# A change to a kernel

A Trainium2 kernel in raw Bass. Each change is traced through the code before it is run; then its result is given, and at the end why.

## The inputs

From the reference program:

~~~python
kernel_name = 'mk_sandwich_d2_jaxref_r8_893c63'
~~~

The reference program's inputs, by name, type and shape:

~~~text
L0_attn_x: float32 [4, 512, 256]
L0_attn_A_log: float32 [256, 16]
L0_attn_D: float32 [256]
L0_attn_W_xproj: float32 [96, 256]
L0_attn_W_dt: float32 [256, 64]
L0_attn_b_dt: float32 [256]
L0_ffn_gamma: float32 [256]
L0_ffn_beta: float32 [256]
L0_ffn_weight: float32 [256, 256]
L0_ffn_bias: float32 [256]
L0_ffn_alpha: float32 [256]
L1_attn_W_delta: float32 [256, 128]
L1_attn_W_dt: float32 [128, 256]
L1_attn_b_dt: float32 [256]
L1_attn_W_B: float32 [256, 16]
L1_attn_W_C: float32 [256, 16]
L1_attn_A_log: float32 [256, 16]
L1_attn_D: float32 [256]
L1_ffn_gate_w: float32 [16, 256]
L1_ffn_w1: float32 [16, 176, 256]
L1_ffn_w2: float32 [16, 256, 176]
L1_ffn_w3: float32 [16, 176, 256]
L1_ffn_sw1: float32 [352, 256]
L1_ffn_sw2: float32 [256, 352]
L1_ffn_sw3: float32 [352, 256]
~~~

## The kernel

This version passes the check below. Parts that the changes do not touch are left out, as marked.

~~~python
import concourse.bass as bass
from concourse import mybir
from contextlib import ExitStack
F32 = mybir.dt.float32
BF16 = mybir.dt.bfloat16
U32 = mybir.dt.uint32
ALU = mybir.AluOpType
ACT = mybir.ActivationFunctionType
AX = mybir.AxisListType
P = 128
D = 256
H = D // P
BATCH, SEQ = 4, 512
T = BATCH * SEQ
C = T // P
CQ = 4
Q = C // CQ
N = 16
# ... lines 19 to 24 left out
EPS = 1e-5
STEPS = BATCH * N
STATE_RING, ABAR_RING, CREP_RING, V_RING, B_RING = 4, 4, 4, 4, 2
PAIR = 2 * N
# ... lines 29 to 36 left out
def sandwich_kernel(nc, x, eye, a_log, d_skip, w_in, w_dt, b_dt, gamma, beta, weight, bias, alpha,
                    gate_wt, upper, counts, w13, w2, w2s, row_id, c_rows, x_sorted, y_tok, out):
    ctx = ExitStack()
    with ctx:
        def sb(name, shape, dt=F32):
            return ctx.enter_context(nc.sbuf_tensor(name, shape, dt))
        def sem(name):
            return ctx.enter_context(nc.semaphore(name))
        X = sb("residual", [P, C, D])
        tok_a = sb("tok_a", [P, C, D])
        feat_a = sb("feat_a", [P, H, T])
        arena = sb("arena", [P, 3 * H * T // 1])
        dtT = arena[:, 0:H * T].rearrange("p (h t) -> p h t", h=H)
# ... lines 50 to 58 left out
        bcT = rings[0:2 * N, ring_end:ring_end + T]
        v_ring = rings[:, ring_end:ring_end + V_RING * CQ * D].rearrange("p (r c d) -> p r c d", r=V_RING, c=CQ)
        dtpT = rings[:, ring_end + T:ring_end + 2 * T]
        bc_rows = [dtpT[RANK[0]:RANK[0] + 2 * N, :], bcT]
# ... lines 63 to 69 left out
        b_tok = sb("b_tok", [P, C, N])
        ident_bf = sb("ident_bf", [P, P], BF16)
        a_sb = [sb(f"a_sb{l}", [P, H, N]) for l in range(2)]
        dskip_sb = [sb(f"dskip_sb{l}", [P, H]) for l in range(2)]
        win_sb = [sb(f"win_sb{l}", [P, H, RANK[l] + 2 * N]) for l in range(2)]
        wdt_sb = [sb(f"wdt_sb{l}", [RANK[l], D]) for l in range(2)]
        bdt_sb = [sb(f"bdt_sb{l}", [P, H]) for l in range(2)]
        gamma_sb, beta_sb, bias_sb, alpha_sb = (sb(f"{n}_sb", [P, H]) for n in ("gamma", "beta", "bias", "alpha"))
# ... lines 78 to 126 left out
        y_k = [tok_a, w13_sb[:, 0].rearrange("p e i -> p (e i)")[:, 0:C * D].rearrange("p (c d) -> p c d", c=C)]
        st6 = sb("st6", [P, C, 6])
        mom, mom_y, mom_r = (sb(n, [P, C, 2]) for n in ("mom", "mom_y", "mom_r"))
        std = sb("std", [P, C])
        rstd, shift = sb("rstd", [P, C]), sb("shift", [P, C])
        std_y, std_r, rstd_y, rstd_r, minus_rstd = (sb(n, [P, C]) for n in ("std_y", "std_r", "rstd_y", "rstd_r", "minus_rstd"))
# ... lines 133 to 150 left out
        both = [ctx.enter_context(nc.psum_tensor(f"both{i}", [P, H * SEQ], F32)) for i in range(B_RING)]
        bank = [both[i // H][:, i % H * SEQ:(i % H + 1) * SEQ] for i in range(H * B_RING)]
# ... lines 153 to 166 left out
        var_ready, std_ready = sem("var_ready"), sem("std_ready")
        scale_ready = sem("scale_ready")
        norm_ready = sem("norm_ready")
        tr_ready, tr_copied = sem("tr_ready"), sem("tr_copied")
        d_ready = sem("d_ready")
# ... lines 172 to 178 stand in the diff
        pre_ready, pre_used = sem("pre_ready"), sem("pre_used")
        exp_ready, w_ready, err_ready, ln_ready = (
            sem(n) for n in ("exp_ready", "w_ready", "err_ready", "ln_ready"))
        dt_ready, u_ready, u0_ready, edge_ready = sem("dt_ready"), sem("u_ready"), sem("u0_ready"), sem("edge_ready")
        half_scanned, half_ready = sem("half_scanned"), sem("half_ready")
        a_exp_ready, a_ready = sem("a_exp_ready"), sem("a_ready")
        bc_copied, btok_ready, btok_copied = sem("bc_copied"), sem("btok_ready"), sem("btok_copied")
# ... lines 186 to 207 left out
                             "tgT_copied", "ty_ready", "ty_copied"))
        y_loaded = [[sem(f"y_loaded{k}{q}") for q in range(Q)] for k in range(2)]
        rows_added = sem("rows_added")
        weights_ready, mix_ready, mixed = sem("weights_ready"), sem("mix_ready"), sem("mixed")
# ... lines 212 to 223 stand in the diff
        combine = [("gates", 1), ("gates", 2), ("m_add", 0), ("m_stat", 0), ("m_norm", 0), ("m_stat", 1), ("m_norm", 1),
                   ("m_out", 0), ("m_stat", 2), ("m_norm", 2), ("m_out", 1), ("m_stat", 3), ("m_norm", 3),
                   ("m_stat", 4), ("m_norm", 4), ("m_out", 2), ("m_out", 3), ("m_out", 4)]
        mix_part = [slice(0, CQ), slice(CQ, 2 * CQ), slice(2 * CQ, 3 * CQ), slice(3 * CQ, 3 * CQ + 2), slice(3 * CQ + 2, C)]
# ... lines 228 to 231 left out
        def norm_of(name):
            return {"y_add": (tok_a, tok_a, y_normed), "f_norm": (tok_a, X, g_normed),
                    "x_norm": (tok_a, X, x_normed), "m_norm": (f_moe, f_moe, m_normed)}[name]
        def f_out(c):
            return f_bank[c // CQ % 2][c % CQ // 2][:, c % 2 * D:(c % 2 + 1) * D]
        def moments(name, l):
            return ((mom_y, std_y, rstd_y) if name[0] == "y" and l == 1 else (mom_r, std_r, rstd_r) if name[0] == "r" else
                    (mom, std, rstd))
        block = ctx.enter_context(nc.Block())
        @block.sync
        def _(sp):
            def load_x(q):
                g = slice(q * CQ, (q + 1) * CQ)
                sp.dma_start(X[:, g, :], x.rearrange("(c p) d -> p c d", p=P)[:, g, :]).then_inc(ld_x[q], 16)
            def load_ssm(l):
                sp.dma_start(win_sb[l][:, :, :], w_in[l].rearrange("(h p) r -> p h r", p=P)).then_inc(ld_win[l], 16)
                sp.dma_start(wdt_sb[l][:, :], w_dt[l]).then_inc(ld_dt[l], 16)
                sp.dma_start(bdt_sb[l][:, :], b_dt[l]).then_inc(ld_dt[l], 16)
# ... lines 250 to 256 left out
            for dst, src in ((gamma_sb, gamma), (beta_sb, beta), (bias_sb, bias), (alpha_sb, alpha)):
# ... lines 258 to 267 left out
            def store_c(l):
                for q in range(Q):
                    t = slice(q * SEQ, (q + 1) * SEQ)
                    sp.wait_ge(bc_copied if l else proj_copied, q + 1)
                    sp.dma_start(c_rows[l][:, t], bc_rows[l][N:2 * N, t]).then_inc(c_stored[q], 16)
# ... lines 273 to 288 left out
            for s in range(STEPS):
                load_c(1, s)
                if s == 0:
                    sp.wait_ge(dt_ready, 2 * BATCH * H)
# ... lines 293 to 312 left out
            for c in range(0, C, 2):
                sp.wait_ge(out_ready, c // 2 + 1)
                sp.dma_start(out.rearrange("(c p) d -> p c d", p=P)[:, c:c + 2, :], X[:, c:c + 2, :]).then_inc(stored, 16)
            sp.wait_ge(stored, 16 * C // 2)
        @block.vector
        def _(dve):
            steps = [0]
            norms = [0]
            stat_of = {}
            def done(ins, times=1):
                steps[0] += times
                return ins.then_inc(dve_done, 1)
            def settle():
                dve.wait_ge(dve_done, steps[0])
            def stat(src, q, ready=None, count=0, each=1, into=mom):
# ... lines 328 to 332 left out
                settle()
# ... lines 334 to 337 left out
                stat_of[q] = norms[0]
            def x_of(c):
                return X[:, c, :]
            def scale(name, q):
                g = mix_part[q] if name == "m_norm" else slice(q * CQ, (q + 1) * CQ)
                dve.wait_ge(std_ready, stat_of[q])
                done(dve.reciprocal(rstd[:, g], std[:, g]))
                settle()
                if name != "x_norm" or use_act(q):
# ... lines 347 to 355 stand in the diff
                settle()
                done(dve.tensor_tensor(kept[:, :], kept[:, :], shift[:, :], ALU.add))
                settle()
                done(dve.scalar_tensor_tensor(kept[:, :], kept[:, :], -1.0, mean_in[:, :], ALU.mult, ALU.subtract))
            def x_scales(q):
                g = slice(q * CQ, (q + 1) * CQ)
                dve.wait_ge(std_ready, stat_of[q])
                dve.reciprocal(x_scale[:, g], std[:, g]).then_inc(x_scaled, 1)
            def softmax():
                done(dve.tensor_copy(weights, top8[:, :, 0:2]))
                settle()
                done(dve.tensor_tensor(gates[:, :, :], gates[:, :, :], top8[:, :, 0:1].to_broadcast([P, C, E + 2]), ALU.subtract))
                settle()
                dve.tensor_tensor(gates[:, :, :], gates[:, :, :], x_scale[:, :].unsqueeze(2).to_broadcast([P, C, E + 2]), ALU.mult)\
                   .then_inc(sm_in, 1)
            def softmax_sums():
                dve.wait_ge(sm_out, 1)
                done(dve.tensor_reduce(row[:, :], gates[:, :, 0:E], AX.X, ALU.add))
                settle()
                done(dve.reciprocal(row[:, :], row[:, :]))
                settle()
                dve.tensor_tensor(weights, weights, row[:, :].unsqueeze(2).to_broadcast([P, C, 2]), ALU.mult)\
                   .then_inc(weights_ready, 1)
            def stage(name, q, l):
# ... lines 380 to 382 left out
                if name == "x_stat":
# ... lines 384 to 392 left out
                elif name == "x_norm" and l < 2:
                    if l == 0:
                        dve.wait_ge(std_ready, stat_of[q])
                        done(dve.reciprocal(rstd[:, g], std[:, g]))
                        settle()
                        done(dve.tensor_copy(mean_in[:, g], mom[:, g, 0]))
                    else:
                        scale(name, q)
                        if use_act(q):
                            return
                    for c in range(q * CQ, (q + 1) * CQ):
                        dve.tensor_scalar(tok_a[:, c, :], X[:, c, :], mom[:, c, 0:1], rstd[:, c:c + 1], ALU.subtract,
                                          ALU.mult).then_inc(norm_ready, 1)
                elif name == "b_cols":
# ... lines 407 to 411 left out
                elif name == "err":
# ... lines 413 to 416 left out
                    for h in range(H):
                        i = k * H + h + 1
                        dve.wait_ge(exp_ready, i)
                        dve.tensor_scalar(w_buf[:, h, t], uT[:, h, t], 1.0, None, ALU.add).then_inc(w_ready, 1)
                    for h in range(H):
                        i = k * H + h + 1
# ... lines 423 to 428 stand in the diff
                elif name == "dt":
                    if q == Q - 1:
                        dve.wait_ge(utr_copied, l * Q * 2 + 2)
                        for h in range(H):
                            dve.tensor_scalar(d_diag[:, h, :], ident[:, :], dskip_sb[l][:, h:h + 1], None, ALU.mult)\
                               .then_inc(d_ready, 1)
                    settle()
                    for h in range(H):
                        dve.wait_ge(ln_ready, k * H + h + 1)
                        dve.tensor_tensor(dtT[:, h, t], dtT[:, h, t], w_buf[:, h, t], ALU.add).then_inc(dt_ready, 1)
                    for h in range(H - 1):
                        dve.wait_ge(dt_ready, k * H + h + 1)
                        dve.tensor_tensor(uT[:, h, t], dtT[:, h, t], feat_a[:, h, t], ALU.mult).then_inc(u0_ready, 1)
                elif name == "y_stat":
# ... lines 443 to 445 left out
                elif name == "y_add":
                    if q >= 2:
                        dve.wait_ge(std_ready, stat_of[q])
                        if l == 1:
                            dve.reciprocal(rstd_y[:, g], std_y[:, g]).then_inc(scale_ready, 1)
                        else:
# ... lines 452 to 459 stand in the diff
                    dve.wait_ge(std_ready, stat_of[q])
                    done(dve.reciprocal(rstd_r[:, g], std_r[:, g]))
                    settle()
                    for c in range(q * CQ, (q + 1) * CQ):
                        dve.scalar_tensor_tensor(X[:, c, :], f_out(c), rstd_r[:, c:c + 1], X[:, c, :], ALU.mult, ALU.add)\
                           .then_inc(r_added, 1)
                elif name == "pick":
# ... lines 467 to 473 left out
                    settle()
                    for c in range(q * CQ, (q + n) * CQ):
                        done(dve.max(top8[:, c, :], gates[:, c, 0:E]))
                    settle()
                    for c in range(q * CQ, (q + n) * CQ):
                        done(dve.max_index(top8i[:, c, :], top8[:, c, :], gates[:, c, 0:E]))
                    settle()
                    done(dve.tensor_copy(top2[:, g, :], top8i[:, g, 0:2]))
                    settle()
# ... lines 483 to 487 left out
                    settle()
                    dve.tensor_tensor(picked[:, g, :], onehot[0][:, g, :], onehot[1][:, g, :], ALU.add).then_inc(onehot_ready, 1)
            def ssm_weights(l):
                dve.wait_ge(ld_ssm[l], 32)
                dve.wait_ge(a_exp_ready, l + 1)
                dve.tensor_scalar(a_sb[l][:, :, :], a_sb[l][:, :, :], -1.0, None, ALU.mult).then_inc(a_ready, 1)
            def b_columns(l):
                dve.wait_ge(btok_ready, l + 1)
                dve.tensor_copy(b_tok[:, :, :], bank[0][:, :].rearrange("p (c k) -> p c k", c=C)[:, :, 0:N])\
                   .then_inc(btok_copied, 1)
            def y_stat_part(l, b, j):
                if j < CQ:
                    dve.wait_ge(ysum_free[b], l * 2 + j // 2 + 1)
                    done(dve.bn_stats(st6[:, b * CQ + j, :], tok_a[:, b * CQ + j, :]))
                else:
                    settle()
# ... lines 504 to 507 left out
                    stat_of[b] = norms[0]
            def y_out(l):
                dve.wait_ge(state_free, l * STEPS + PAIR - 1)
                for j in range(2):
                    c = 2 * j
                    dve.tensor_copy(tok_a[:, c:c + 2, :], ysum_of[0][j][:, :].rearrange("p (c d) -> p c d", c=2))\
                       .then_inc(ysum_free[0], 1)
            def scan(l):
                settle()
                base = l * STEPS
                dve.wait_ge(edge_ready, len(abar_pair))
                for s in range(STEPS):
# ... lines 520 to 524 left out
                    if s < STEPS - 1:
                        dve.tensor_tensor_scan(h_s, decay_s.rearrange("p h t -> p (h t)"), both[s % B_RING][:, :],
                                               0.0, ALU.mult, ALU.add).then_inc(h_ready, 1)
                    else:
                        dve.tensor_tensor_scan(h_s[:, 0:SEQ], decay_s[:, 0], bank[s % B_RING * H][:, :],
                                               0.0, ALU.mult, ALU.add).then_inc(half_scanned, 1)
                        dve.tensor_tensor_scan(h_s[:, SEQ:H * SEQ], decay_s[:, 1], bank[s % B_RING * H + 1][:, :],
                                               0.0, ALU.mult, ALU.add).then_inc(h_ready, 1)
                    if s == STEPS - 2:
                        dve.wait_ge(std_ready, stat_of[1])
                        if l == 0:
                            dve.reciprocal(rstd_y[:, 0:2 * CQ], std_y[:, 0:2 * CQ]).then_inc(scale_ready, 2)
# ... lines 537 to 542 left out
            def ffn_weights():
# ... lines 544 to 548 left out
                settle()
                for h in range(H):
                    done(dve.bn_aggr(mom[:, C - H + h, :], st6[:, C - H + h, :]))
                settle()
                for h in range(H):
                    ins = dve.tensor_scalar(fw_sb[:, h, :], fw_sb[:, h, :], mom[:, C - H + h, 0:1], None, ALU.subtract)
                ins.then_inc(fsign_in, 1)
                dve.wait_ge(fsign_in, 2)
                dve.tensor_tensor(scaled_bias[:, :], bias_sb[:, :], alpha_sb[:, :], ALU.mult).then_inc(bias_ready, 1)
            dve.memset(zeros[:, :], 0.0).then_inc(zeros_ready, 1)
            dve.memset(ones[:, :], 1.0)
            dve.memset(eps_sb[:, :], EPS)
            dve.memset(eps2_sb[:, :], EPS * EPS)
# ... lines 562 to 568 stand in the diff
                stage(name, q, 2)
            shared_done = [0]
            def shared_gates(n):
                for i in range(shared_done[0], shared_done[0] + n):
# ... lines 573 to 575 left out
                    dve.scalar_tensor_tensor(gated[:, c % 2, g * INTER:(g + 1) * INTER], bank[g][:, INTER:2 * INTER],
                                             x_scale[:, c:c + 1], silu[:, g, :], ALU.mult, ALU.mult).then_inc(gated_ready, 1)
# ... lines 578 to 581 left out
            done(dve.tensor_tensor_scan(chunk_end.rearrange("p e c -> p (e c)"), not_first, chunk_count, 0.0, ALU.mult, ALU.add))
            settle()
            done(dve.tensor_tensor(more_rows, chunk_end[:, :, C - 1:C].to_broadcast([P, E, E]),
                                   iota_rows.unsqueeze(1).to_broadcast([P, E, E]), ALU.is_gt))
            settle()
            done(dve.tensor_reduce(tiles_e[:, :], more_rows, AX.X, ALU.add))
            done(dve.tensor_tensor(chunk_end, chunk_end, chunk_count.rearrange("p (e c) -> p e c", e=E), ALU.subtract))
            settle()
            done(dve.tensor_tensor_scan(tile_end[:, :], ones[:, 0:E], tiles_e[:, :], 0.0, ALU.mult, ALU.add))
            settle()
            done(dve.tensor_tensor(row0[:, :], tile_end[:, :], tiles_e[:, :], ALU.subtract))
            settle()
            done(dve.scalar_tensor_tensor(chunk_end, row0[:, :].unsqueeze(2).to_broadcast([P, E, C]), float(P), chunk_end,
                                          ALU.mult, ALU.add))
            settle()
            done(dve.tensor_tensor(slot, work[0][:, 0:C * E].rearrange("p (c e) -> p c e", c=C),
                                   chunk_end.rearrange("p e c -> p c e"), ALU.add))
            shared_gates(2)
            settle()
            for k in range(2):
                done(dve.tensor_tensor(slot_k, slot, onehot[k], ALU.mult))
                settle()
                done(dve.tensor_reduce(slot_f[:, k, :], slot_k, AX.X, ALU.add))
                settle()
# ... lines 606 to 608 left out
            settle()
            done(dve.tensor_reduce(tile_ef[:, :], past_end, AX.X, ALU.add))
            settle()
# ... lines 612 to 615 left out
            settle()
            done(dve.tensor_copy(slot_tile[:, :, :], slot_part[:, :, :]))
            settle()
            for k in range(2):
                done(dve.scalar_tensor_tensor(slot_row[:, k, :], slot_tile[:, k, :], -float(P), slot_f[:, k, :], ALU.mult, ALU.add))
            settle()
            for k in range(2):
# ... lines 623 to 629 left out
                settle()
                dve.tensor_tensor(inv_tile[:, k, :, 0:TILES], inv_tile[:, k, :, TILES:],
                                  iota_block[:, k, :].unsqueeze(2).to_broadcast([P, C, TILES]), ALU.mult).then_inc(inverse_in, 1)
                dve.wait_ge(inverse_in, 2 * k + 1)
                dve.tensor_scalar(inv_tile[:, k, :, TILES:], inv_tile[:, k, :, TILES:], row_sb[:, 0:1], None,
                                  ALU.mult).then_inc(inverse_in, 1)
                shared_gates(2)
            def token_rows():
                dve.wait_ge(inverse_ready, 1)
                done(dve.tensor_copy(inv_sb[:, :], work[1][:, TILES:2 * TILES]))
                settle()
                done(dve.scalar_tensor_tensor(inv_sb[:, :], work[1][:, 0:TILES], float(P), inv_sb[:, :], ALU.mult, ALU.add))
                done(dve.scalar_tensor_tensor(spare_sb[:, :], work[1][:, 0:TILES], 0.0, spare_sb[:, :], ALU.is_equal, ALU.mult))
                settle()
                dve.tensor_tensor(dest[:, :], inv_sb[:, :], spare_sb[:, :], ALU.add).then_inc(rows_ready, 1)
            done(dve.tensor_scalar(spare_sb[:, :], iota_tile, float(P), row_sb[:, 0:1], ALU.mult, ALU.add))
# ... lines 646 to 651 left out
            def tile_gate(at, i):
                dve.wait_ge(tsilu_ready, at(i + 1))
                dve.tensor_tensor(gated[:, i % 2, 0:INTER], silu[:, i % 2, :], bank[i % 2][:, INTER:2 * INTER],
                                  ALU.mult).then_inc(tgated_ready, 1)
# ... lines 656 to 671 left out
            def restore(q):
                dve.wait_ge(rows_normed, C)
                for c in range(q * CQ, (q + 1) * CQ):
                    done(dve.tensor_scalar(X[:, c, :], X[:, c, :], mean_in[:, c:c + 1], None, ALU.add))
# ... lines 676 to 678 left out
            for name, q in combine:
                if name == "m_add":
                    dve.wait_ge(moe_copied, (q + 1) * CQ)
                    for k in range(2):
                        dve.wait_ge(y_loaded[k][q], 16)
                        for c in range(q * CQ, (q + 1) * CQ):
                            dve.scalar_tensor_tensor(f_moe[:, c, :], y_k[k][:, c, :], weights[:, c, k:k + 1], f_moe[:, c, :],
                                                           ALU.mult, ALU.add).then_inc(rows_added, 1)
# ... lines 687 to 689 left out
                elif name == "m_stat":
# ... lines 691 to 695 left out
                    settle()
                    for c in range(g.start, g.stop):
                        ins = dve.bn_aggr(mom[:, c, :], st6[:, c, :])
                    ins.then_inc(var_ready, 1)
                    norms[0] += 1
                    stat_of[q] = norms[0]
                elif name == "m_norm":
                    scale(name, q)
                else:
                    for c in range(mix_part[q].start, mix_part[q].stop, 2):
                        dve.wait_ge(m_normed, c + 2)
                        dve.tensor_tensor(X[:, c:c + 2, :], X[:, c:c + 2, :], f_moe[:, c:c + 2, :], ALU.add).then_inc(out_ready, 1)
        @block.scalar
        def _(act):
            roots, norms = [0], [0]
            def root(g, of=(mom, std), twice=False):
                roots[0] += 1
                act.wait_ge(var_ready, roots[0])
                act.activation(of[1][:, g], of[0][:, g, 1], ACT.Sqrt, bias=eps2_sb[:, 0:1] if twice else eps_sb[:, 0:1],
                               scale=1.0 + EPS if twice else 1.0).then_inc(std_ready, 1)
            def normalise(name, q, l):
                norms[0] += 1
# ... lines 718 to 723 stand in the diff
                    act.wait_ge(shift_ready, (q + 1) * CQ)
                dst, src, signal = norm_of(name)
                for c in range(g.start, g.stop):
                    y = last_y(c) if name == "y_add" and q >= 2 else mix(c) if name == "m_norm" and q else src[:, c, :]
                    if name == "y_add" and l == 1:
                        ins = act.activation(dst[:, c, :], y, ACT.Copy, scale=rstd_y[:, c:c + 1])
                    else:
                        ins = act.activation(dst[:, c, :], y, ACT.Identity, scale=rstd[:, c:c + 1], bias=shift[:, c:c + 1])
                    ins.then_inc(signal, 1)
            def row_norm(c):
                act.wait_ge(x_scaled, c // CQ + 1)
                act.activation(tok_a[:, c, :], X[:, c, :], ACT.Copy, scale=x_scale[:, c:c + 1]).then_inc(rows_normed, 1)
            def stage(name, q, l):
# ... lines 737 to 739 left out
                if name in ("x_stat", "y_stat", "f_stat", "r_stat", "m_stat"):
                    root(mix_part[q] if name == "m_stat" else g, moments(name, l)[0:2], name == "f_stat")
                    if (name, q, l) == ("x_stat", Q - 1, 2):
                        act.preload_act_table_set("silu_and_others")
                elif name in ("y_add", "f_norm", "m_norm") or name == "x_norm" and l == 1 and use_act(q):
                    normalise(name, q, l)
                elif name == "f_mm":
                    if q == 0:
                        act.wait_ge(bias_ready, 1)
                    for h in range(H):
                        act.wait_ge(ffn_ready, q * H + h + 1)
                        act.activation(feat_a[:, h, t], bank[4 + h][:, :], ACT.Identity, scale=alpha_sb[:, h:h + 1],
                                       bias=scaled_bias[:, h:h + 1]).then_inc(scaled, 1)
                elif name == "turn":
                    for h in range(H):
                        act.wait_ge(tr_ready, k * H + h + 1)
                        act.activation(feat_a[:, h, t], turn_bank[l][h][:, :], ACT.Copy).then_inc(tr_copied, 1)
                elif name == "proj":
# ... lines 758 to 766 stand in the diff
                            act.wait_ge(ld_ssm[i], 32)
                            act.activation(a_sb[i][:, :, :], a_sb[i][:, :, :], ACT.Exp).then_inc(a_exp_ready, 1)
                        act.wait_ge(fsign_in, 2)
                        act.activation(fw_sign[:, :, :], fw_sb[:, :, :], ACT.Sign).then_inc(fsign_out, 1)
                elif name == "pre":
                    if q == 0:
                        act.preload_act_table_set("natural_log_exp_and_others")
# ... lines 774 to 786 stand in the diff
                elif name == "u_turn":
                    if l == 0 and q == 0:
# ... lines 789 to 795 stand in the diff
                        act.wait_ge(utr_ready, k * 2 + j + 1)
                        act.activation(tok_a[:, q * CQ + 2 * j:q * CQ + 2 * j + 2, :],
                                       u_bank[l][j][:, :].rearrange("p (c d) -> p c d", c=2), ACT.Copy).then_inc(utr_copied, 1)
                    if q == 1:
                        for b in range(Q):
                            act.wait_ge(c_stored[b], 16 * (l + 1))
                        act.wait_ge(btok_copied, l + 1)
                    if q in (1, 2):
# ... lines 804 to 809 stand in the diff
                    for h in range(H):
                        act.wait_ge(ftr_ready, q * H + h + 1)
                        act.activation(a_signT[:, h, t], bank[2 + h][:, :], ACT.Sign, scale=gamma_sb[:, h:h + 1],
                                       bias=beta_sb[:, h:h + 1]).then_inc(ftr_copied, 1)
# ... lines 814 to 816 left out
                elif name == "x_norm" and l == 2:
                    for c in range(q * CQ, (q + 1) * CQ):
                        row_norm(c)
            def decays(l, s):
                b, n = batch_state(s)
                if n == 0:
                    act.wait_ge(a_ready, l + 1)
                    act.wait_ge(dt_ready, (l * BATCH + b + 2) * H)
                if s >= ABAR_RING:
                    act.wait_ge(h_ready, l * STEPS + s + 2 - ABAR_RING)
                for h in range(H):
                    steps_of = dtT[:, h, b * SEQ:(b + 2) * SEQ].rearrange("p (r t) -> p r t", r=2)
                    act.activation(abar_pair[s // 2 % 2][:, :, h, h:], steps_of[:, :, h:], ACT.Exp,
                                   scale=a_sb[l][:, h, n:n + 1]).then_inc(abar_ready, 1)
            def input_part(l, s):
# ... lines 832 to 834 left out
                for j in range(CQ):
                    c = b * CQ + j
                    dst, src = ((v_ring[:, s % V_RING, j, 0:P], ident[:, :]) if j < diagonals(s) else
                                (v_ring[:, s % V_RING, j, :], tok_a[:, c, :]))
                    ins = act.activation(dst, src, ACT.Copy, scale=b_tok[:, c, n:n + 1])
                ins.then_inc(v_ready, 1)
            def scan(l):
                act.wait_ge(utr_copied, (l + 1) * Q * 2)
                for s in range(V_RING, STEPS, 2):
                    input_part(l, s)
                    input_part(l, s + 1)
                    if s == PAIR + SUM_LAG + 1:
                        act.wait_ge(state_free, l * STEPS + PAIR)
                        for j in range(2):
                            c = CQ + 2 * j
                            act.activation(tok_a[:, c:c + 2, :], ysum_of[1][j][:, :].rearrange("p (c d) -> p c d", c=2), ACT.Copy)\
                               .then_inc(ysum_free[1], 1)
                    decays(l, s)
            for name, q in in_turn(into_ssm, range(Q)):
                stage(name, q, 0)
            def first_norms(l):
                act.preload_act_table_set("sqrt_and_others")
                for b in range(2):
                    root(slice(b * CQ, (b + 1) * CQ), moments("y", l)[0:2])
                for b in range(2):
# ... lines 860 to 868 stand in the diff
                if name not in ("y_stat", "y_add") or q >= 2:
                    stage(name, q, 2)
            def mix_weights(first):
# ... lines 872 to 874 left out
                for n in range(first, min(first + 3, 2 * C)):
                    ins = act.activation(mix_diag[n], ident[:, :], ACT.Copy, scale=weights[:, n // 2, n % 2:n % 2 + 1])
                    if n % (2 * CQ) == 2 * CQ - 1:
                        ins.then_inc(mix_ready, 1)
            def shared(lo, hi):
                for c in range(lo, hi + 2):
                    if c < hi:
                        for g in range(2):
                            act.wait_ge(up_ready, 2 * c + g + 1)
                            act.wait_ge(x_scaled, c // CQ + 1)
                            act.activation(silu[:, g, :], bank[g][:, 0:INTER], ACT.Silu, scale=x_scale[:, c:c + 1])\
                               .then_inc(silu_ready, 1)
                    if lo <= c - 1 < hi:
                        k = (c - 1) % 2
                        act.wait_ge(gT_ready, c)
                        act.activation(gatedT[:, k, 0:2, :], bank[2 + k][:, 0:2 * P].rearrange("p (a b) -> p a b", a=2), ACT.Copy)
                        act.activation(gatedT[0:SR, k, 2, :], bank[2 + k][0:SR, 2 * P:3 * P], ACT.Copy).then_inc(gT_copied, 1)
                        if c == C:
                            act.preload_act_table_set("sqrt_and_others")
                    if c - 2 >= lo:
# ... lines 895 to 897 left out
                        act.activation(f_moe[:, c - 2, :], ysum[c % 2][:, 0:D], ACT.Copy).then_inc(moe_copied, 1)
                        if c == SHARED_FIRST - 1:
                            stage("softmax", 0, 2)
# ... lines 901 to 904 left out
            def turned_out(k):
                act.activation(gatedT[:, k, 0, :], bank[2 + k][:, 0:P], ACT.Copy)
                return act.activation(gatedT[0:IR, k, 3, :], bank[2 + k][0:IR, P:2 * P], ACT.Copy)
# ... lines 908 to 920 left out
            for name, q in combine[1:]:
                stage(name, q, 2)
        @block.gpsimd
        def _(pool):
            def product(l):
                for s in range(STEPS):
                    pool.wait_ge(crep_loaded[s % CREP_RING], 16 * (l * STEPS // CREP_RING + s // CREP_RING + 1))
                    if s == STEPS - 1:
                        pool.wait_ge(half_scanned, l + 1)
                        h_first = state[:, s % STATE_RING, 0:SEQ]
                        pool.tensor_tensor(h_first, h_first, crep[:, s % CREP_RING, :], ALU.mult).then_inc(half_ready, 1)
                        pool.wait_ge(h_ready, l * STEPS + s + 1)
                        h_second = state[:, s % STATE_RING, SEQ:H * SEQ]
                        pool.tensor_tensor(h_second, h_second, crep[:, s % CREP_RING, :], ALU.mult).then_inc(hc_ready, 1)
# ... lines 935 to 938 left out
                    pool.tensor_tensor(h_both, h_both, c_row, ALU.mult).then_inc(hc_ready, 1)
            def stage(name, q, l):
                g = slice(q * CQ, (q + 1) * CQ)
                if name == "y_add":
                    for c in range(q * CQ, (q + 1) * CQ):
                        pool.wait_ge(y_normed, (l - 1) * C + c + 1)
                        pool.tensor_tensor(X[:, c, :], X[:, c, :], tok_a[:, c, :], ALU.add).then_inc(y_added, 1)
                elif name == "dt":
                    k = l * Q + q
                    t = slice(q * SEQ, (q + 1) * SEQ)
                    pool.wait_ge(dt_ready, (k + 1) * H)
                    pool.tensor_tensor(uT[:, H - 1, t], dtT[:, H - 1, t], feat_a[:, H - 1, t], ALU.mult).then_inc(u_ready, 1)
            for decay in abar_pair:
                pool.memset(decay[:, :, H - 1, 0:1], 0.0).then_inc(edge_ready, 1)
# ... lines 953 to 959 stand in the diff
                stage(name, q, 2)
            pool.wait_ge(h_ready, 2 * STEPS)
            pool.memset(gatedT[:, :, :, :], 0.0).then_inc(gT_cleared, 1)
            pool.wait_ge(sorted_zeroed, 16 * TILES)
            for k in range(2):
                pool.wait_ge(slots_ready, k + 1)
                for c in range(C):
# ... lines 967 to 969 left out
                    pool.indirect_dma_start(out=x_sorted, out_offset=bass.IndirectOffsetOnAxis(ap=slot_u[k][:, c:c + 1], axis=0),
                                            in_=tok_a[:, c, :], in_offset=None).then_inc(sorted_ready, 16)
# ... lines 972 to 977 left out
        def _(pe):
            idle_turns = {("turn", 0): 16, ("turn", 1): 22, ("gate", 0): 2, ("turn", 2): 6, ("gate", 1): 4, ("turn", 3): 6,
# ... lines 980 to 985 left out
            def stage(name, q, l):
# ... lines 987 to 989 left out
                    stay_busy(idle_turns[name, q], bank[5 if y_two_read[0] else 3])
                if name == "turn":
                    y_two_read[0] = l == 2 and q >= 2
# ... lines 993 to 1001 stand in the diff
                    if l == 1 and q == 0:
                        pe.wait_ge(scaled, Q * H)
                    if l == 2 and q == 0:
# ... lines 1005 to 1012 left out
                elif name == "proj":
# ... lines 1014 to 1020 left out
                    if k > Q:
                        pe.wait_ge(bc_copied, k - Q)
                    pe.wait_ge(tr_copied, (k + 1) * H)
                    for j, (lo, hi) in enumerate([(0, r), (r, r + 2 * N)] if l else [(0, r + 2 * N)]):
# ... lines 1025 to 1027 left out
                        ins.then_inc(proj_ready, 1)
                elif name == "pre":
                    pe.wait_ge(proj_copied, k + 1)
                    if q == 0:
                        pe.wait_ge(ld_dt[l], 32)
                        if l:
# ... lines 1034 to 1039 stand in the diff
                elif name == "b_cols":
                    if q == 1:
                        b_columns(l)
                elif name == "dt" and l == 0 and q == 0:
# ... lines 1044 to 1054 left out
                elif name == "u_turn":
# ... lines 1056 to 1062 left out
                            for h in range(H):
                                ins = pe.transpose(u_bank[l][j][:, (i * H + h) * P:(i * H + h + 1) * P],
                                                   uT[:, h, c * P:(c + 1) * P], ident[:, :])
                        ins.then_inc(utr_ready, 1)
# ... lines 1067 to 1073 stand in the diff
                        for j in range(CQ):
                            ins = pe.transpose(bank[2 + h][:, j * P:(j + 1) * P], tok_a[:, q * CQ + j, h * P:(h + 1) * P],
                                               ident[:, :])
                        ins.then_inc(ftr_ready, 1)
                elif name == "f_mm":
# ... lines 1079 to 1088 left out
                elif name == "f_back":
# ... lines 1090 to 1101 left out
            def scan(l):
                base = l * STEPS
                def inputs(s):
# ... lines 1105 to 1107 left out
                    for h in range(H):
                        for j in range(CQ):
                            o = both[s % B_RING][:, h * SEQ + j * P:h * SEQ + (j + 1) * P]
                            if j < diagonals(s):
                                c = batch_state(s)[0] * CQ + j
                                pe.matmul(o, tok_a[:, c, h * P:(h + 1) * P], v_ring[:, s % V_RING, j, 0:P], start=True, stop=True)
# ... lines 1114 to 1118 left out
                def total(s):
# ... lines 1120 to 1133 left out
                    for h in range(H):
                        if s == STEPS - 1:
                            pe.wait_ge(hc_ready, base + s + 1) if h else pe.wait_ge(half_ready, l + 1)
                        for j in range(CQ):
                            ins = pe.matmul(y_part(b, j, h), state[:, s % STATE_RING, h * SEQ + j * P:h * SEQ + (j + 1) * P],
                                            ident[:, :], start=n == 0 and h == 0 and j % 2 == 0, stop=n == N - 1, is_transpose=True,
                                            skip_group_check=True)
                    ins.then_inc(state_free, 1)
# ... lines 1142 to 1147 stand in the diff
                    if s == 1:
                        stage("u_turn", Q - 1, l)
                    if s >= SUM_LAG:
                        total(s - SUM_LAG)
# ... lines 1152 to 1160 left out
            def b_columns(l):
                pe.wait_ge(bc_copied if l else proj_copied, Q)
                lo = 0 if l else RANK[0]
                for c in range(C):
                    ins = pe.transpose(bank[0][:, c * 2 * N:(c + 1) * 2 * N], bc_rows[l][:, c * P:(c + 1) * P],
                                       ident[lo:lo + 2 * N, lo:lo + 2 * N])
                ins.then_inc(btok_ready, 1)
            pe.wait_ge(ld_ident, 16)
            for name, q in in_turn(into_ssm, range(Q)):
# ... lines 1170 to 1178 stand in the diff
            def up(xT, e, k):
                for h in range(H):
                    ins = pe.matmul(bank[k][:, 0:2 * INTER], xT[h], w13_sb[:, h, e, :], start=h == 0, stop=h == H - 1)
                return ins
            def turn(k):
# ... lines 1184 to 1255 left out
            def tile_step(at, i):
# ... lines 1257 to 1269 left out
                if i >= 0:
                    pe.wait_ge(tgated_ready, at(i + 1))
                    turn(i % 2).then_inc(tgT_ready, 1)
# ... lines 1273 to 1286 left out
            shared(SHARED_FIRST, C)
            pe.wait_ge(moe_copied, C)
            for q in range(Q - 1, len(mix_part)):
                shared_part(q)
# ... lines 1291 to 1297 stand in the diff
    return 2 if 1 <= batch_state(s)[1] <= 2 * CQ else 3
def in_turn(stages, batches=range(Q - 1, -1, -1)):
    for step in range(len(stages) + Q - 1):
        for q in batches:
            if 0 <= step - q < len(stages):
                yield stages[step - q], q
# ... lines 1304 to 1316 left out
def run_tiles(engine, step, begin=-2):
    first = UNROLLED
    rounds = (TILES - 2 - first) // LOADS
    for i in range(begin, first):
        step(Tile(), i)
    with engine.Fori(0, rounds) as m:
        for k in range(LOADS):
            step(Tile(m), first + k)
    for i in range(first + rounds * LOADS, TILES):
        step(Tile(), i)
def kernel(**inputs):
# ... lines 1328 to 1334 left out
    arrays = {
# ... lines 1336 to 1344 left out
        **{n: i[f"L0_ffn_{n}"].reshape(H, P).T for n in ("gamma", "beta", "bias", "alpha")},
# ... lines 1346 to 1358 left out
    ap["c_rows"] = [nc.dram_tensor(f"c_rows{l}", (N, T), F32, kind="Internal").ap() for l in range(2)]
# ... lines 1360 to 1363 left out
    return r.results[0]["out"].reshape(BATCH, SEQ, D)
~~~

## The check

Each version is built for the chip and then run in the instruction-level simulator with its race detector on. The run must end, and the outputs must be finite and agree with the reference within bounds. A version can fail by a data race, a semaphore race, a deadlock, NaN or inf, wrong values, a read of memory that it has not written, or a refusal by the build. The simulator fills memory that was never written with NaN and refuses most reads of bytes that still belong to an earlier tile.

## Change 1, to the kernel above

~~~diff
--- before.py
+++ after.py
@@ -172,7 +172,8 @@
         ftr_ready, ftr_copied = sem("ftr_ready"), sem("ftr_copied")
         y_normed, x_normed, m_normed, y_added, r_added = (
             sem(n) for n in ("y_normed", "x_normed", "m_normed", "y_added", "r_added"))
-        shift_ready, bias_ready = sem("shift_ready"), sem("bias_ready")
+        shift_ready, bias_ready, minus_ready = sem("shift_ready"), sem("bias_ready"), sem("minus_ready")
+        g_first, relu_ready = sem("g_first"), sem("relu_ready")
         g_normed, x_scaled, rows_normed = sem("g_normed"), sem("x_scaled"), sem("rows_normed")
         scaled, ftok_ready = sem("scaled"), sem("ftok_ready")
         proj_ready, proj_copied = sem("proj_ready"), sem("proj_copied")
@@ -212,12 +213,27 @@
         inverse_in, inverse_ready, rows_ready = sem("inverse_in"), sem("inverse_ready"), sem("rows_ready")
         out_ready = sem("out_ready")
         into_ssm = ["x_stat", "x_norm", "turn", "proj", "pre", "err", "log", "b_cols", "dt", "u_turn"]
-        out_of_ssm = ["y_stat", "y_add"]
-        ffn = ["f_stat", "f_norm", "f_turn", "f_mm", "f_back", "r_stat", "r_add"]
-        middle = list(in_turn(out_of_ssm + ffn + into_ssm, range(Q)))
         first_y = [("y_stat", 0), ("y_stat", 1), ("y_add", 0), ("y_add", 1), ("y_stat", 2), ("y_stat", 3), ("y_add", 2)]
-        first_f = [("y_add", 0), ("y_add", 1), ("y_stat", 2), ("y_stat", 3), ("y_add", 2), ("y_add", 3), ("f_stat", 0), ("f_norm", 0)]
-        middle = first_f + [step for step in middle if step not in first_f + first_y]
+        vector_middle = [
+            ("y_stat", 2), ("y_stat", 3), ("y_add", 2), ("f_stat", 0), ("f_stat", 1), ("y_add", 3), ("f_norm", 0), ("f_stat", 2),
+            ("f_norm", 1), ("f_norm", 2), ("f_stat", 3), ("r_stat", 0), ("r_add", 0), ("f_norm", 3), ("x_stat", 0), ("r_stat", 1),
+            ("x_norm", 0), ("r_add", 1), ("r_stat", 2), ("x_stat", 1), ("r_add", 2), ("x_norm", 1), ("r_stat", 3), ("x_stat", 2),
+            ("r_add", 3), ("x_stat", 3), ("x_norm", 2), ("relu", 0), ("x_norm", 3), ("err", 0), ("relu", 1), ("dt", 0), ("err", 1),
+            ("relu", 2), ("dt", 1), ("err", 2), ("relu", 3), ("dt", 2), ("err", 3), ("b_cols", 1), ("dt", 3)]
+        scalar_middle = [
+            ("y_stat", 2), ("y_add", 2), ("y_stat", 3), ("f_stat", 0), ("f_stat", 1), ("y_add", 3), ("f_turn", 0), ("f_stat", 2),
+            ("f_mm", 0), ("f_turn", 1), ("f_norm", 2), ("f_stat", 3), ("r_stat", 0), ("f_mm", 1), ("f_turn", 2), ("f_norm", 3),
+            ("x_stat", 0), ("f_mm", 2), ("r_stat", 1), ("f_turn", 3), ("f_mm", 3), ("r_stat", 2), ("turn", 0), ("x_stat", 1),
+            ("x_norm", 1), ("proj", 0), ("r_stat", 3), ("x_stat", 2), ("bc", 0), ("turn", 1), ("x_stat", 3), ("pre", 0), ("proj", 1),
+            ("exp", 0), ("bc", 1), ("turn", 2), ("pre", 1), ("log", 0), ("exp", 1), ("proj", 2), ("turn", 3), ("log", 1), ("bc", 2),
+            ("pre", 2), ("exp", 2), ("proj", 3), ("log", 2), ("bc", 3), ("pre", 3), ("u_turn", 0), ("exp", 3), ("decays", 1),
+            ("log", 3), ("u_turn", 1), ("u_turn", 2), ("u_turn", 3)]
+        tensor_middle = [
+            ("f_turn", 0), ("f_mm", 0), ("f_turn", 1), ("f_back", 0), ("f_mm", 1), ("f_turn", 2), ("f_back", 1), ("f_mm", 2),
+            ("f_turn", 3), ("f_back", 2), ("f_mm", 3), ("turn", 0), ("f_back", 3), ("proj", 0), ("turn", 1), ("pre", 0), ("proj", 1),
+            ("turn", 2), ("pre", 1), ("proj", 2), ("turn", 3), ("pre", 2), ("proj", 3), ("pre", 3), ("u_turn", 0), ("b_cols", 1),
+            ("u_turn", 1), ("u_turn", 2)]
+        pool_middle = [("y_add", q) for q in range(Q)] + [("dt", q) for q in range(Q)]
         last = first_y + [("x_stat", 0), ("turn", 0), ("y_add", 3), ("turn", 1), ("x_stat", 1), ("gate", 0), ("turn", 2),
                 ("x_stat", 2), ("gate", 1), ("pick", 0), ("turn", 3), ("x_stat", 3), ("gate", 2), ("pick", 1),
                 ("gate", 3), ("pick", 2), ("x_norm", 0)]
@@ -347,9 +363,7 @@
                     dve.scalar_tensor_tensor(shift[:, g], mom[:, g, 0], -1.0, rstd[:, g], ALU.mult, ALU.mult)\
                        .then_inc(scale_ready, 1)
             def y_scale(g, n):
-                done(dve.reciprocal(rstd[:, g], std[:, g]))
-                settle()
-                dve.tensor_scalar(minus_rstd[:, g], rstd[:, g], -1.0, None, ALU.mult).then_inc(scale_ready, n)
+                dve.reciprocal(rstd[:, g], std[:, g]).then_inc(scale_ready, n)
             def keep():
                 done(dve.scalar_tensor_tensor(kept[:, :], mom_y[:, :, 0], 1.0, rstd_y[:, :], ALU.mult, ALU.mult))
                 done(dve.scalar_tensor_tensor(shift[:, :], mom_r[:, :, 0], 1.0, rstd_r[:, :], ALU.mult, ALU.mult))
@@ -423,6 +437,8 @@
                         dve.wait_ge(w_ready, i)
                         dve.scalar_tensor_tensor(uT[:, h, t], w_buf[:, h, t], -1.0, uT[:, h, t], ALU.add,
                                                  ALU.subtract).then_inc(err_ready, 1)
+                    if l:
+                        dve.wait_ge(relu_ready, (q + 1) * H)
                     for h in range(H):
                         dve.wait_ge(err_ready, k * H + h + 1)
                         done(dve.tensor_tensor(dtT[:, h, t], dtT[:, h, t], uT[:, h, t], ALU.subtract))
@@ -452,8 +468,20 @@
                             y_scale(g, 1)
                 elif name == "f_stat":
                     stat(x_of, q, y_added, q * CQ)
+                elif name == "f_norm" and q < 2:
+                    dve.wait_ge(std_ready, stat_of[q])
+                    done(dve.reciprocal(rstd[:, g], std[:, g]))
+                    settle()
+                    for c in range(q * CQ, (q + 1) * CQ):
+                        dve.tensor_scalar(tok_a[:, c, :], X[:, c, :], mom[:, c, 0:1], rstd[:, c:c + 1], ALU.subtract,
+                                          ALU.mult).then_inc(g_first, 1)
                 elif name == "f_norm":
                     scale(name, q)
+                elif name == "relu":
+                    for h in range(H):
+                        dve.wait_ge(pre_ready, k * H + h + 1)
+                        dve.tensor_scalar(dtT[:, h, t], bank[2 + h][:, :], bdt_sb[l][:, h:h + 1], 0.0, ALU.add, ALU.max)\
+                           .then_inc(relu_ready, 1)
                 elif name == "r_stat":
                     stat(f_out, q, ftok_ready, q * 2, 2, mom_r)
                 elif name == "r_add":
@@ -562,7 +590,7 @@
             for name, q in in_turn(into_ssm, range(Q)):
                 stage(name, q, 0)
             scan(0)
-            for name, q in middle:
+            for name, q in vector_middle:
                 stage(name, q, 1)
             scan(1)
             for name, q in last:
@@ -718,6 +746,8 @@
                 act.wait_ge(scale_ready, norms[0])
                 g = mix_part[q] if name == "m_norm" else slice(q * CQ, (q + 1) * CQ)
                 if name == "y_add" and l == 2:
+                    act.activation(minus_rstd[:, g], rstd[:, g], ACT.Copy, scale=-1.0).then_inc(minus_ready, 1)
+                    act.wait_ge(minus_ready, q + 1)
                     for c in range(g.start, g.stop):
                         act.activation(shift[:, c:c + 1], mom[:, c, 0:1], ACT.Identity, scale=minus_rstd[:, c:c + 1],
                                        bias=kept[:, c:c + 1]).then_inc(shift_ready, 1)
@@ -758,9 +788,9 @@
                     act.wait_ge(proj_ready, 2 * k + 1 - Q if l else k + 1)
                     r = RANK[1] if l else RANK[0] + 2 * N
                     act.activation(dtpT[0:r, t], bank[0][0:r, :], ACT.Copy).then_inc(proj_copied, 1)
-                    if l:
-                        act.wait_ge(proj_ready, 2 * k + 2 - Q)
-                        act.activation(bcT[:, t], bank[1][0:2 * N, :], ACT.Copy).then_inc(bc_copied, 1)
+                elif name == "bc":
+                    act.wait_ge(proj_ready, 2 * k + 2 - Q)
+                    act.activation(bcT[:, t], bank[1][0:2 * N, :], ACT.Copy).then_inc(bc_copied, 1)
                 elif name == "b_cols":
                     if l == 0 and q == 0:
                         for i in range(2):
@@ -774,13 +804,15 @@
                         act.wait_ge(ld_dt[l], 32)
                     for h in range(H):
                         act.wait_ge(pre_ready, k * H + h + 1)
-                        act.activation(dtT[:, h, t], bank[2 + h][:, :], ACT.Relu, bias=bdt_sb[l][:, h:h + 1])
+                        if l == 0:
+                            act.activation(dtT[:, h, t], bank[2 + h][:, :], ACT.Relu, bias=bdt_sb[l][:, h:h + 1])
                         act.activation(uT[:, h, t], bank[2 + h][:, :], ACT.Abs, bias=bdt_sb[l][:, h:h + 1])\
                            .then_inc(pre_used, 1)
+                if name == ("exp" if l else "pre"):
                     for h in range(H):
                         act.wait_ge(pre_used, k * H + h + 1)
                         act.activation(uT[:, h, t], uT[:, h, t], ACT.Exp, scale=-1.0).then_inc(exp_ready, 1)
-                elif name == "log":
+                if name == "log":
                     for h in range(H):
                         act.wait_ge(err_ready, k * H + h + 1)
                         act.activation(w_buf[:, h, t], w_buf[:, h, t], ACT.Ln).then_inc(ln_ready, 1)
@@ -789,7 +821,7 @@
                         act.wait_ge(fwT_ready, 1)
                         act.activation(fw_signT[:, :, :], bank[1][:, 0:D].bitcast(BF16).rearrange("p (h d) -> p h d", h=H),
                                        ACT.Copy).then_inc(fwT_copied, 1)
-                    if q == 1:
+                    if q == 1 and l == 0:
                         for s in range(0, ABAR_RING, 2):
                             decays(l, s)
                     for j in range(2):
@@ -804,6 +836,9 @@
                         act.wait_ge(utr_copied, l * Q * 2 + 4)
                         input_part(l, 2 * q - 2)
                         input_part(l, 2 * q - 1)
+                elif name == "decays":
+                    for s in range(0, ABAR_RING, 2):
+                        decays(l, s)
                 elif name == "f_turn":
                     if q == 0:
                         act.wait_ge(ld_ffn, 80)
@@ -860,9 +895,8 @@
                     normalise("y_add", b, l)
             scan(0)
             first_norms(1)
-            for name, q in middle:
-                if name not in ("y_stat", "y_add") or q >= 2:
-                    stage(name, q, 1)
+            for name, q in scalar_middle:
+                stage(name, q, 1)
             scan(1)
             first_norms(2)
             for name, q in last:
@@ -953,7 +987,7 @@
             for name, q in in_turn(into_ssm, range(Q)):
                 stage(name, q, 0)
             product(0)
-            for name, q in middle:
+            for name, q in pool_middle:
                 stage(name, q, 1)
             product(1)
             for name, q in last:
@@ -993,9 +1027,9 @@
                     if l == 0:
                         pe.wait_ge(norm_ready, (q + 1) * CQ)
                     elif l == 1 and use_act(q):
-                        pe.wait_ge(x_normed, (q // 2 + 1) * CQ)
+                        pe.wait_ge(x_normed, CQ)
                     elif l == 1:
-                        pe.wait_ge(norm_ready, (Q + q // 2 + 1) * CQ)
+                        pe.wait_ge(norm_ready, (Q + q + (q == 0)) * CQ)
                     else:
                         pe.wait_ge(y_added, C + (q + 1) * CQ)
                     src = X if l == 2 else tok_a
@@ -1034,6 +1068,8 @@
                             pe.wait_ge(ftr_copied, Q * H)
                     if k:
                         pe.wait_ge(pre_used, k * H)
+                    if k > Q:
+                        pe.wait_ge(relu_ready, q * H)
                     for h in range(H):
                         pe.matmul(bank[2 + h][:, :], wdt_sb[l][:, h * P:(h + 1) * P], dtpT[0:RANK[l], t],
                                   start=True, stop=True).then_inc(pre_ready, 1)
@@ -1067,7 +1103,7 @@
                     if q < len(turns_behind_u):
                         stay_busy(turns_behind_u[q], bank[5 if l else 7])
                 elif name == "f_turn":
-                    pe.wait_ge(g_normed, (q + 1) * CQ)
+                    pe.wait_ge(g_normed, (q - 1) * CQ) if q >= 2 else pe.wait_ge(g_first, (q + 1) * CQ)
                     if q:
                         pe.wait_ge(ftr_copied, q * H)
                     for h in range(H):
@@ -1142,6 +1178,8 @@
                 if l == 0:
                     pe.wait_ge(fwT_copied, 1)
                 pe.wait_ge(pre_used, (l + 1) * BATCH * H)
+                if l:
+                    pe.wait_ge(relu_ready, BATCH * H)
                 pe.wait_ge(utr_copied, l * Q * 2 + 4)
                 for s in range(STEPS):
                     inputs(s)
@@ -1170,9 +1208,8 @@
                 if (name, q) != ("u_turn", Q - 1):
                     stage(name, q, 0)
             scan(0)
-            for name, q in middle:
-                if (name, q) != ("u_turn", Q - 1):
-                    stage(name, q, 1)
+            for name, q in tensor_middle:
+                stage(name, q, 1)
             scan(1)
             for name, q in last:
                 stage(name, q, 2)
@@ -1291,7 +1328,7 @@
             for q in range(1, len(mix_part)):
                 routed_part(q)
 def use_act(q):
-    return q % 2 == 1
+    return q == 1
 def batch_state(s):
     return s // PAIR * 2 + s % 2, s % PAIR // 2
 def diagonals(s):
~~~

### Trace

1. The diff, in order:
 - Semaphores `minus_ready`, `g_first`, `relu_ready` are added.
 - `middle` becomes four per-engine lists.
 - `y_scale` loses its `minus_rstd` write, and ACT makes it in `y_add` for l == 2.
 - DVE `err` waits on `relu_ready` for l = 1.
 - DVE `f_norm` for q < 2 normalises `tok_a` itself. New DVE `relu` reads `bank[2+h]` into `dtT`.
 - ACT: `bc`, `exp` and `decays` become separate stages, and Relu is kept only for l = 0.
 - Pool and PE follow their own lists.
 - PE waits for `turn`, `pre`, `f_turn` and `scan` change. `use_act(q)` becomes `q == 1`.

2. Does the `var_ready` order match between DVE and ACT? `vector_middle` has stats y2 y3 f0 f1 f2 f3 r0 x0 r1 r2 x1 r3 x2 x3. `scalar_middle` has the same sequence, so each `root` takes its own statistic. `stat_of` is keyed by q. At `("y_add", 3)` the last stat for q=3 is y3. At `("f_norm", 3)` it is f3. At `("x_norm", 0)` it is x0, and `("r_add", 2)` sees r2 because x2 comes later. All keys are right.

3. Does `scale_ready` match? DVE raises it in y_add 2, y_add 3, f_norm 2, f_norm 3, x_norm 1. ACT calls `normalise` in the order y_add 2, y_add 3, f_norm 2, f_norm 3, x_norm 1. They match. y_add 0 and 1 stay in `first_norms` and are absent from both lists.

4. PE counts.
 - `norm_ready`: layer 0 gives 16, x_norm 0 gives 20, x_norm 2 gives 24, x_norm 3 gives 28. `(Q + q + (q == 0)) * CQ` asks 20, 24, 28.
 - `x_normed` reaches 4, and `CQ` is 4.
 - `g_first` reaches 4 then 8, and `(q + 1) * CQ` asks that. `g_normed` reaches 4 then 8, and `(q - 1) * CQ` asks 4 and 8.
 - `relu_ready`: pre q waits 2q, `scan` waits 8.

5. Hazards on `tok_a` in the new DVE `f_norm`. Pool reads `tok_a` chunks 0-3 in y_add, and `stat(x_of, q, y_added, q * CQ)` for f_stat 0 precedes the overwrite (its body is partly left out). `rstd` is settled before use, and `mom` is behind `std_ready`. x_norm 0 rewrites the same chunks after r_stat 0 took `ftok_ready`, hence after PE's f_turn 0. `shift` and `rstd` columns of q=2 are rewritten only after `std_ready` of x_stat 2, which ACT issues after its f_norm 2.

6. Can f_mm 0 overwrite `bank[4 + h]` while an ACT y_add still reads `last_y`? `g_first` no longer implies y_add 3 on ACT. f_mm must consume `a_signT` from ACT f_turn 0, which stands after y_add 3 in `scalar_middle`. Its wait lines are left out. f_turn 0 itself writes banks 2 and 3, the `both[1]` pair, whose scan readers ran earlier on DVE. Nothing printed breaks this.

7. PE now issues turn 0 before f_back 3. `pe.wait_ge(scaled, Q * H)` needs ACT f_mm 3, which precedes ACT turn 0. ACT turn 0 writes `feat_a` columns of q=0, while f_back 3 concerns q=3. turn 1 comes after f_back 3. No overlap.

8. Cycle search, first part.
 - PE f_turn 3 needs ACT f_norm 3, which needs DVE f_norm 3, after r_stat 0 and r_add 0.
 - These need PE f_back 0 and ACT r_stat 0. Both stand before f_turn 3 and f_norm 3 in their lists.
 - PE turn 0 needs DVE x_norm 0, after r_stat 1, which needs f_back 1, already issued.
 
 ACT proj 0 stands before ACT r_stat 3. If PE proj 0 waited for all of `r_added`, r_add 3 would need r_stat 3 and a ring would close. The relevant PE lines are left out. An even-q use of bank 0 would need only r_add 2, whose root is earlier. No cycle can be asserted.

9. Cycle search, late part.
 - PE proj 1 waits `bc_copied` 1, and ACT bc 0 precedes ACT proj 1.
 - PE pre 1 (k=5) waits `pre_used` 10 and `relu_ready` 2. DVE relu 0 needs only pre_ready 10 and x_norm 2.
 - ACT log 0 needs DVE err 0, which needs ACT exp 0, earlier. DVE x_norm 3 before it needs x_stat 3, also earlier on ACT.
 - DVE dt 0 follows relu 1, whose pre 1 is on ACT before log 0. The middle trips 1 and 2 go likewise, but there ACT pre 2 and pre 3 stand after log 1 and log 2; DVE relu 2 and relu 3 wait only for `pre_ready`.
 - Last: ACT u_turn 0 needs dt 0. exp 3 feeds err 3, and log 3 follows. DVE b_cols 1 needs PE b_cols after u_turn 0 and `bc_copied` 4. DVE dt 3 waits `utr_copied` 10, supplied by ACT u_turn 0. ACT decays ask `dt_ready` 12, which is dt 1 complete, before err 2 on DVE. No ring.

10. Moved `decays`: it keeps its waits `a_ready` and `dt_ready`. Its writes go to `abar_pair`, and `dt_ready` 12 is the old requirement too. `input_part` still waits for `btok_copied` and `c_stored` in u_turn 1, before touching `v_ring` over `bcT`. Slots 2 and 3 cover `dtpT` and are filled at q=2, after pre 3 finished. Calling `stage("u_turn", Q - 1, l)` in scan remains the single call on PE.

11. New `relu`: `bdt_sb[1]` is loaded before PE issues pre, by `pe.wait_ge(ld_dt[l], 32)`, and `pre_ready` carries that to DVE. `dtT` from layer 0 was last read by ACT before `proj_copied` 5, also carried by `pre_ready`. `err` waits `relu_ready` (q+1)*H, so the read of `dtT` is ordered. One PSUM tensor input and fp32 into SBUF is legal.

12. DVE relu and ACT Abs both start from `pre_ready` and both read `bank[2 + h]`. Is that a conflict? Bytes are only read, so no ordinary data race exists. The Trainium skill's PSUM page says ScalarE and VectorE reads of one bank and quadrant at the same time do collide on silicon. Whether the simulator's detector counts two reads is not stated. This is a real hazard on hardware and an open risk for the check.

13. ACT chain split: `if name == ("exp" if l else "pre")` lets l = 0 run its Exp right after Abs, as before. For l = 1 `exp` waits `pre_used`. `if name == "log"` heads the later elifs, and no name in the lists matches two branches wrongly. The log table preload at pre 0 comes after the last Sqrt, x_stat 3.

14. `minus_rstd`: ACT waits `scale_ready`, writes it, waits `minus_ready` q+1, then reads. y_add for l = 2 runs q = 0, 1, 2, 3, so the counts are 1 to 4. `y_scale(g, n)` drops only its own settle pair, so `steps` stays consistent.

15. Dropping ACT b_cols for l = 1 is harmless: the printed branch acts only for l == 0. DVE's b_cols body is left out. If it did layer-1 work at q=0, `a_ready` 2 would be missed. ACT prepares both layers at l == 0, which points the other way.

16. Weighing: no printed line gives a certain fault. First in risk is the unordered ACT and DVE read pair on banks 2 and 3, then the unseen `r_added` wait at proj 0. The riskiest new write, `dtT` by DVE, is closed by `dve.wait_ge(relu_ready, (q + 1) * H)` and by `pre_ready`. The forecast is that the version passes.

Verdict before the run: it passes the check (chance of passing: 66 in 100).

### Result

The version failed with a data race.

~~~text
PsumBankConflict: PSUM bank conflict (core 0): DVE READ(both1) and the earlier Activation READ(both1) both use PSUM bank 2, partitions 0-31, and nothing orders them: the earlier instruction is Activation instruction #449 and engine DVE is only synchronized with Activation instructions through #444.
Prior Instruction I-2921 : ACT Activation wait:S[pre_ready]>=9 out=[dt.float32@arena_set+4096:[[12288, 128], [1, 512]]] in=[dt.float32@both1_set:[[1024, 128], [1, 512]], dt.float32@bdt_sb1_set:[[2, 128], [1, 1]], 1, 0] func=ActivationFunctionType.Abs  update:S[pre_used]++1
Current Instruction I-1249 : DVE TensorScalarPtr wait:S[pre_ready]>=9 out=[dt.float32@arena_set:[[12288, 128], [1, 512]]] in=[dt.float32@both1_set:[[1024, 128], [1, 512]], dt.float32@bdt_sb1_set:[[2, 128], [1, 1]], 0] op0=AluOpType.add reverse0=False op1=AluOpType.max reverse1=False apply_transpose=False is_tensor_scalar_addr=False is_scalar_tensor_tensor=False is_tensor_tensor_scan=False negate_second_output=False  update:S[relu_ready]++1
~~~

## Trying a fix

Step 12 found it: DVE I-1249 and ACT I-2921 (#449, Abs) both wait only for `pre_ready` 9 and read `both1`, bank 2; DVE is synchronized only through #444. The repair must order the two reads. `pre_used`, which Abs raises, does so for both values of `h`.

~~~diff
--- before.py
+++ after.py
@@ -480,5 +480,5 @@
                 elif name == "relu":
                     for h in range(H):
-                        dve.wait_ge(pre_ready, k * H + h + 1)
+                        dve.wait_ge(pre_used, k * H + h + 1)
                         dve.tensor_scalar(dtT[:, h, t], bank[2 + h][:, :], bdt_sb[l][:, h:h + 1], 0.0, ALU.add, ALU.max)\
                            .then_inc(relu_ready, 1)
~~~

Each Abs waits for its `pre_ready` count, so `pre_used` 9 to 16 carries the matmul as well as the Abs to DVE. PE still waits for `relu_ready` before it rewrites the banks. No ring appears: ACT pre 1, 2 and 3 need at most err 0, err 1 and err 2 through the logs, each before the matching relu on DVE. The main risk is a second fault in left-out lines that this one hid. Chance of passing: 85 in 100.

The patched version passed the check.

The run confirms the cure: with `pre_used` in place of `pre_ready`, the race is gone and no ring or second fault appears; the patched version was not run on a chip. The overlap given up includes that of `relu` with the Abs of the same `h`, which the bank forbids anyway. DVE may still read bank 2 while ACT reads bank 3. No other printed place needs the same repair.

## Why change 1 failed

The deciding rule comes from the message and from the Trainium skill's page on PSUM: two engines must not access one bank and quadrant at once, reads against reads included. A shared wait on the producing matmul releases both readers and orders neither.

Before the change ACT issued both reads, Relu and then Abs, so no cross-engine pair existed.

A chip would be exposed too: the page reports a ScalarE read with a VectorE read raising `PSUM_COLLISION` on 20 of 20 executes, with colliding readers mostly getting wrong data. Those streams were made to overlap; this kernel was not run on a chip.

The trace in hindsight. Step 12 found the exact pair and cited the right page, then left it open: "Whether the simulator's detector counts two reads is not stated." That sentence is true of the check as printed, and only the message settles that the detector does count them. The missing order itself was certain from the code, and should have weighed against a forecast of passing.

Step 16 ranked this read pair first in risk, yet said "no printed line gives a certain fault" and forecast a pass, although nothing orders the two reads on any schedule.

Step 11 calls the operand legal, which is true, but treats only the ordering of `dtT` and `bdt_sb[1]`, not that of the bank read.

The `r_added` risk at `proj` 0 from step 8 did not stop the patched version, whose patch leaves it untouched.

To carry over. When a change moves one of two reads of a PSUM bank to another engine, check that the two reads are still ordered wherever they share a bank and quadrant, for example by a wait on a semaphore that the other read raises or through a chain of such waits; a shared wait on the producing matmul leaves them unordered, and two reads alone can collide.
